# A change to a kernel

A Trainium2 kernel in raw Bass. Each change is traced through the code before it is run; then its result is given, and at the end why.

## The inputs

The reference program's inputs, by name, type and shape:

~~~text
x: float32 [50000, 256]
src: int32 [12500]
dst: int32 [12500]
L0_gnn_W: float32 [256, 8, 32]
L0_gnn_att_src: float32 [8, 32]
L0_gnn_att_dst: float32 [8, 32]
L0_gnn_bias: float32 [256]
L1_gnn_thetas: float32 [3, 256, 256]
L1_gnn_phis: float32 [3, 256, 256]
L1_gnn_gammas: float32 [3, 256]
L1_gnn_betas: float32 [3, 256]
~~~

## The kernel

This version passes the check below. Parts that the changes do not touch are left out, as marked.

~~~python
from contextlib import ExitStack
import struct
import concourse.bass as bass
from concourse import mybir
from concourse.alu_op_type import AluOpType as ALU
ACT = mybir.ActivationFunctionType
AX = mybir.AxisListType
F32 = mybir.dt.float32
I32 = mybir.dt.int32
P = 128
N = 50000
E = 12500
D = 256
H = 8
HD = D // H
L = 3
G = 4
SUP = G * P
NS = -(-E // SUP)
EP = NS * SUP
NC = EP // P
EPS = 1e-5
# ... lines 23 to 35 left out
NB = P // H
BQ = EP // NB
assert NB * BQ == EP
PR = 10
PG = N // (P * PR)
PTAIL = N - PG * P * PR
PRE_RING = 4
# ... lines 43 to 46 left out
def gnn(nc, x, src, dst, w, att_src, att_dst, bias, theta_t, phi_t, gammas, betas, out):
    ctx = ExitStack()
    with ctx:
        def sem(name):
            return ctx.enter_context(nc.semaphore(name))
        def sb(name, shape, dt=F32):
            return ctx.enter_context(nc.sbuf_tensor(name, shape, dt))
# ... lines 54 to 57 left out
        slot_dram = nc.dram_tensor("slot_of", (P * (-(-N // P)), 1), I32).ap()
        score_dram = nc.dram_tensor("scores", (H, EP), F32).ap()
        alpha_dram = nc.dram_tensor("alphas", (H, EP), F32).ap()
        xd_dram = nc.dram_tensor("x_dst", (EP, D), F32).ap()
        x1_dram = nc.dram_tensor("x1", (N, D), F32).ap()
        x1s_dram = nc.dram_tensor("x1_src", (EP, D), F32).ap()
        agg_dram = [nc.dram_tensor(f"agg{l}", (EP, D), F32).ap() for l in range(L - 1)]
        big = sb("big", [P, NS * 2 * SUP])
        ARENA = 21504
        arena = sb("arena", [P, ARENA])
        def part_of(lo, n, rows=P):
            assert lo + n <= ARENA
            return arena[0:rows, lo:lo + n]
        ident = sb("ident", [P, P])
        shift_down = sb("shift_down", [P, P])
# ... lines 73 to 78 stand in the diff
        w_sb = sb("w_sb", [P, 2, D])
        v_att = sb("v_att", [P, 2, 2, H])
        gb = sb("gb", [P, 2, L, 2])
        eps_b = sb("eps_b", [P, 1])
        idx = sb("idx", [P, 6, NC], I32)
        slot_of_pos = sb("slot_of_pos", [P, NC], I32)
        slot = sb("slot", [P, NC], I32)
# ... lines 86 to 91 stand in the diff
        s_params = sem("params")
        s_bias = sem("bias")
        s_signs = sem("signs")
        s_sign_col = sem("sign_col")
# ... lines 96 to 100 left out
        s_masks = sem("masks")
# ... lines 102 to 104 left out
        s_idx = sem("idx")
        s_weights = sem("weights")
        s_theta = sem("theta")
        s_phi = sem("phi")
# ... lines 109 to 114 stand in the diff
        s_pre_stat = sem("pre_stat")
        s_pre_mv = sem("pre_mv")
        s_pre_std = sem("pre_std")
        s_pre_newton = sem("pre_newton")
        s_pre_shift = sem("pre_shift")
# ... lines 120 to 126 left out
        s_score = sem("score")
# ... lines 128 to 133 left out
        s_soft = sem("soft")
        s_soft_flags = sem("soft_flags")
        s_soft_rows = sem("soft_rows")
        s_soft_cols = sem("soft_cols")
        s_soft_exp = sem("soft_exp")
        s_alpha = sem("alpha")
# ... lines 140 to 145 stand in the diff
        s_x1_stat = sem("x1_stat")
        s_x1_mv = sem("x1_mv")
        s_x1_std = sem("x1_std")
        s_x1_newton = sem("x1_newton")
        s_x1_shift = sem("x1_shift")
# ... lines 151 to 153 left out
        s_conv_got = [sem(f"conv_got_{b}") for b in range(3)]
        s_x1s_stored = [sem(f"x1s_stored_{b}") for b in range(3)]
# ... lines 156 to 163 left out
        s_conv_summed = sem("conv_summed")
        s_conv_ends = sem("conv_ends")
# ... lines 166 to 212 left out
        rows_in = part_of(0, 4096).rearrange("p (b a g f) -> p b a g f", b=2, a=2, g=G)
        turned = part_of(4096, 4096).rearrange("p (b a j q) -> p b a j q", b=2, a=2, j=2)
        pre = part_of(8192, PRE_RING * PR * D).rearrange("p (b r f) -> p b r f", b=PRE_RING, r=PR)
        stat = sb("stat", [P, 2, PR, 6])
        mv = sb("mv", [P, 2, PR, 2])
        std = sb("std", [P, 2, PR])
        inv = sb("inv", [P, PRE_RING, PR])
        step = sb("step", [P, PR])
        shift = sb("shift", [P, PRE_RING, PR])
        score = sb("score", [H, 2, SUP])
        h_big = big[:, :].rearrange("p (t j q) -> p t j q", t=NS, j=2)
        x1_big = big[:, :].rearrange("p (t g f) -> p t g f", t=NS, g=G)
        sm, nx = [part_of(LISTS + i * BQ, BQ) for i in range(2)]
        sc, neg_s, neg_n, fw, bw = [part_of(i * BQ, BQ) for i in range(5)]
        soft_col = sb("soft_col", [P, 4])
        soft_row = sb("soft_row", [1, 4, P])
# ... lines 229 to 235 stand in the diff
        stat1 = sb("stat1", [P, 2, G, 6])
        mv1 = sb("mv1", [P, 2, G, 2])
        std1 = sb("std1", [P, 2, G])
        inv1 = sb("inv1", [P, 2, G])
        step1 = sb("step1", [P, G])
        shift1 = sb("shift1", [P, 2, G])
        RC = 3
        conv_in = part_of(0, 6144).rearrange("p (b a g f) -> p b a g f", b=RC, a=2, g=G)
        far_t = part_of(6144, 2048).rearrange("p (b j q) -> p b j q", b=2, j=2)
# ... lines 245 to 251 stand in the diff
        mask_n = part_of(16896, 1024).rearrange("p (b q) -> p b q", b=2)
        part = sb("part", [P, 2, 2, NS])
# ... lines 254 to 257 left out
        y_tile = part_of(0, DENSE_RING * PR * D).rearrange("p (b r f) -> p b r f", b=DENSE_RING, r=PR)
        fin_x = part_of(10240, 2048).rearrange("p (b g f) -> p b g f", b=2, g=G)
        fin_rows = part_of(12288, 2048).rearrange("p (b g f) -> p b g f", b=2, g=G)
        fin_t = part_of(14336, 2048).rearrange("p (b j q) -> p b j q", b=2, j=2)
        unused = part_of(16384, PR * D).rearrange("p (r f) -> p r f", r=PR)
        c_rows = part_of(18944, D)
# ... lines 264 to 266 left out
        msq = sb("msq", [P, DENSE_RING, PR])
        def in_steps(stages, count):
            for s in range(count + max(lag for lag, _ in stages)):
                for lag, f in stages:
                    if 0 <= s - lag < count:
                        f(s - lag)
        def node_rows(g):
            if g == PG:
                return slice(PG * P * PR, N), PTAIL, 1
            return slice(g * P * PR, (g + 1) * P * PR), P, PR
        def setup_pool(pl):
            pl.memset(sort_buf[0], PAD_KEY).then_inc(s_key_pad, 1)
            pl.memset(ident[:, :], 0.0).then_inc(s_const, 1)
            pl.memset(signs[:, :, :], 1.0).then_inc(s_const, 1)
            pl.wait_ge(s_const, 2)
            pl.affine_select(out=ident[:, :], in_=ident[:, :], compare_op=ALU.not_equal, fill=1.0, base=0,
                             pattern=[[-1, P]], channel_multiplier=1).then_inc(s_const, 1)
# ... lines 284 to 288 left out
                flip(2 + b, 4 << b, 1 << b, 3 << b)
            flip(8, P, P // 2, P)
# ... lines 291 to 301 stand in the diff
                             pattern=[[-1, P]], channel_multiplier=1).then_inc(s_const, 1)
# ... lines 303 to 309 stand in the diff
                sp.dma_start(ids_i[0:IDP, k, :], ids[0:E].rearrange("(p q) -> p q", q=IDC)).then_inc(s_ids, 16)
            sp.dma_start(rbias[:, :], bias.partition_broadcast(P)).then_inc(s_bias, 16)
# ... lines 312 to 318 left out
            sp.wait_ge(s_const, CONST)
            sp.dma_start(slot_dram.rearrange("(p r) c -> p (r c)", p=P), slot_fill).then_inc(s_slot_init, 16)
        PARAMS = 6 * 16
        def keys_dve(v):
            v.wait_ge(s_ids, 32)
# ... lines 324 to 342 left out
        def sort_dve(v):
# ... lines 344 to 349 left out
            def flip_free(k):
                nonlocal n
                a = sort_buf[cur].rearrange("p (l q) -> p l q", l=2)
                v.tensor_tensor(a, a, signs[:, k, :].unsqueeze(1).to_broadcast([P, 2, P]), ALU.mult).then_inc(s_sort, 1)
# ... lines 354 to 424 left out
        def sort_pe(pe):
# ... lines 426 to 429 left out
            for i, (n, cur) in enumerate(SORT_MARKS):
                pe.wait_ge(s_sort, n)
                for k in range(2):
                    pe.transpose(turned_keys[i % 2][:, k * P:(k + 1) * P], sort_buf[cur][:, k * P:(k + 1) * P], ident[:, :]).then_inc(s_sort_turned, 1)
        def lists_dve(v):
# ... lines 435 to 454 left out
            v.scalar_tensor_tensor(end_id, cont[:, :, 1:P + 1], float(SKIP), ext[:, :, 1:P + 1], ALU.mult, ALU.add).then_inc(s_lists, 1)
            v.tensor_scalar(s_mask[:, 0, :], cont[:, 1, 0:P], BIG, -BIG, ALU.mult, ALU.add).then_inc(s_masks, 1)
            v.tensor_scalar(s_mask[:, 1, :], cont[:, 1, 1:P + 1], -1.0, 1.0, ALU.mult, ALU.add).then_inc(s_masks, 1)
            v.wait_ge(s_lists_turned, 6)
            quad = bank[0].rearrange("p (i q) -> p i q", q=P)
            v.tensor_scalar(idx[:, D_DST:S_SRC + 1, :], quad[:, 0:2, 0:NC], -1.0, float(N - 1), ALU.add, ALU.min).then_inc(s_idx, 1)
            v.tensor_scalar(idx[:, D_SRC:S_DST + 1, :], quad[:, 2:4, 0:NC], float(N - 1), None, ALU.min).then_inc(s_idx, 1)
            v.tensor_scalar(idx[:, D_END:S_END + 1, :], bank[1].rearrange("p (i q) -> p i q", q=P)[:, 0:2, 0:NC], -1.0, None, ALU.add).then_inc(s_idx, 1)
        def lists_pe(pe):
            pe.wait_ge(s_const, CONST)
            pe.wait_ge(s_decoded, 8)
            pe.matmul(bank[7][:, 8:10], shift_down[:, :], ext[:, :, P], start=True, stop=True).then_inc(s_edge_cols, 1)
            pe.matmul(bank[7][:, 10:12], shift_up[:, :], ext[:, :, 1], start=True, stop=True).then_inc(s_edge_cols, 1)
            for k in range(2):
                pe.transpose(bank[0][:, k * P:(k + 1) * P], ext[:, k, 1:P + 1], ident[:, :]).then_inc(s_lists_turned, 1)
            for k in range(2):
                pe.transpose(bank[0][:, (2 + k) * P:(3 + k) * P], low_f[:, k, :], ident[:, :]).then_inc(s_lists_turned, 1)
            pe.wait_ge(s_lists, 1)
            for k in range(2):
                pe.transpose(bank[1][:, k * P:(k + 1) * P], end_id[:, k, :], ident[:, :]).then_inc(s_lists_turned, 1)
# ... lines 475 to 484 left out
        def soft_masks_sync(sp):
# ... lines 486 to 488 left out
            for flat, tile in ((same_dram, sm), (next_dram, nx)):
                for h in range(H):
                    sp.dma_start(tile[h * NB:(h + 1) * NB, :], flat.rearrange("(b q) -> b q", q=BQ)).then_inc(s_soft_in, 16)
        def weights_dve(v):
# ... lines 493 to 498 left out
                v.wait_ge(s_weights, n)
            for a in range(2):
# ... lines 501 to 506 stand in the diff
            for c in range(NC):
# ... lines 508 to 516 stand in the diff
            if u:
                a.wait_ge(s_pre_stored[b], 16 * u)
            a.dma_start(pre[0:p, b, 0:r, :], x[rows, :].rearrange("(p r) f -> p r f", r=r)).then_inc(s_pre_x[b], 16)
        def pre_store(a, g):
            rows, p, r = node_rows(g)
            b = g % PRE_RING
            a.wait_ge(s_pre_normed, g + 1)
# ... lines 524 to 536 stand in the diff
            m.then_inc(s_pre_stat, 1)
            v.wait_ge(s_pre_stat, g + 1)
            if g > 1:
                v.wait_ge(s_pre_std, g - 1)
            for n in range(r):
                m = v.bn_aggr(mv[0:p, e, n, :], stat[0:p, e, n, :])
            m.then_inc(s_pre_mv, 1)
        def pre_std(a, g):
# ... lines 545 to 547 left out
            if g > 1:
                a.wait_ge(s_pre_newton, 4 * (g - 1))
            a.activation(std[0:p, e, 0:r], mv[0:p, e, 0:r, 1], ACT.Sqrt, bias=eps_b[0:p, :]).then_inc(s_pre_std, 1)
# ... lines 551 to 574 stand in the diff
            m.then_inc(s_pre_normed, 1)
        def gat_pool(pl):
            pl.wait_ge(s_idx, 3)
            for t in range(NS):
# ... lines 579 to 582 left out
                for a, k in ((1, D_DST), (0, D_SRC)):
                    for g in range(G):
                        pl.indirect_dma_start(rows_in[:, par, a, g, :], None, x[:, :],
                                              bass.IndirectOffsetOnAxis(ap=idx[:, k, t * G + g:t * G + g + 1], axis=0)).then_inc(s_row_got[par], 16)
        def gat_pe(pe):
            pe.wait_ge(s_weights, 8)
            pe.wait_ge(s_idx, 3)
            def turn(t):
# ... lines 591 to 598 left out
            def products(t):
                par = t % 2
                pe.wait_ge(s_row_kept, 4 * t + 4)
                if t:
                    pe.wait_ge(s_score, t)
# ... lines 604 to 614 left out
        def gat_keep(a, t):
# ... lines 616 to 619 left out
            for n in range(4):
                a.wait_ge(s_row_turned, 4 * t + n + 1)
                a.activation(turned[:, par, 1 - n // 2, n % 2, :], bank[n], ACT.Copy).then_inc(s_row_kept, 1)
        def gat_keep_h(a, t):
            for j in range(2):
                a.wait_ge(s_h_done, 2 * t + j + 1)
                a.activation(h_big[:, t, j, :], bank[5 + j], ACT.Identity, bias=bias_t[:, j:j + 1]).then_inc(s_h_kept, 1)
        def gat_score(v, t):
# ... lines 628 to 631 left out
            v.tensor_copy(score[:, par, :], bank[4][0:H, :]).then_inc(s_score, 1)
        def xd_store(sp, t):
            sp.wait_ge(s_row_got[t % 2], 128 * (t // 2 + 1))
            sp.dma_start(xd_dram[t * SUP:(t + 1) * SUP, :].rearrange("(g p) f -> p g f", p=P), rows_in[:, t % 2, 1, :, :]).then_inc(s_xd_stored[t % 2], 16)
        def score_store(sp, t):
            sp.wait_ge(s_score, t + 1)
            sp.dma_start(score_dram[:, t * SUP:(t + 1) * SUP], score[:, t % 2, :]).then_inc(s_score_stored[t % 2], 16)
        def soft_flags_dve(v):
            v.wait_ge(s_soft_in, 2 * H * 16)
            for par in range(2):
                v.wait_ge(s_xd_stored[par], 16 * (NS // 2 + 1 - par))
            v.tensor_scalar(neg_s, sm, BIG, -BIG, ALU.mult, ALU.add).then_inc(s_soft_flags, 1)
            v.tensor_scalar(neg_n, nx, BIG, -BIG, ALU.mult, ALU.add).then_inc(s_soft_flags, 1)
            v.tensor_reduce(soft_col[:, 2:3], sm, AX.X, ALU.min).then_inc(s_soft_flags, 1)
            v.tensor_reduce(soft_col[:, 3:4], nx, AX.X, ALU.min).then_inc(s_soft_flags, 1)
            v.wait_ge(s_soft_flags, 4)
# ... lines 648 to 659 stand in the diff
                sp.wait_ge(s_score_stored[par], 16 * (NS // 2 + 1 - par))
            for par in range(2):
                sp.wait_ge(s_xd_stored[par], 16 * (NS // 2 + 1 - par))
            sp.dma_start(sc, score_dram.rearrange("h (b q) -> (h b) q", q=BQ)).then_inc(s_scores_in, 16)
        def soft_scans(v, step_no, fold, gate_s, gate_n, value, first):
            v.tensor_tensor_scan(fw, gate_s, value, first[0], fold, step_no).then_inc(s_soft, 1)
# ... lines 666 to 684 stand in the diff
            v.scalar_tensor_tensor(sc, sc, SLOPE, sc, ALU.mult, ALU.max).then_inc(s_leaky, 1)
            v.wait_ge(s_leaky, 1)
            soft_scans(v, ALU.max, ALU.add, neg_s, neg_n, sc, (-BIG, -BIG))
        def soft_max_2(v):
            soft_carry_dve(v, 0, 4, 0, ALU.add, ALU.max, 0)
        def soft_max_3(v):
            soft_cols_dve(v, 0, 0)
            soft_scans(v, ALU.max, ALU.add, neg_s, neg_n, sc, (carry_col[:, 0:1], carry_col[:, 1:2]))
            v.wait_ge(s_soft, 7)
            v.tensor_tensor(fw, fw, bw, ALU.max).then_inc(s_soft, 1)
            v.wait_ge(s_soft, 8)
            v.tensor_tensor(sc, sc, fw, ALU.subtract).then_inc(s_soft, 1)
        def soft_exp_act(a):
            a.wait_ge(s_soft, 9)
            a.activation(sc, sc, ACT.Exp).then_inc(s_soft_exp, 1)
        def soft_sum_1(v):
            v.wait_ge(s_soft_exp, 1)
            v.wait_ge(s_soft, 9)
# ... lines 703 to 705 left out
        def soft_sum_3(v):
            soft_cols_dve(v, 9, 2)
            soft_scans(v, ALU.add, ALU.mult, sm, nx, sc, (carry_col[:, 0:1], carry_col[:, 1:2]))
            v.wait_ge(s_soft, 16)
            v.tensor_tensor(fw, fw, sc, ALU.subtract).then_inc(s_soft, 1)
            v.wait_ge(s_soft, 17)
            v.scalar_tensor_tensor(fw, fw, 1e-16, bw, ALU.add, ALU.add).then_inc(s_soft, 1)
            v.wait_ge(s_soft, 18)
            v.reciprocal(bw, fw).then_inc(s_soft, 1)
            v.wait_ge(s_soft, 19)
            v.tensor_tensor(sc, sc, bw, ALU.mult).then_inc(s_alpha, 1)
        def alpha_sync(sp):
            sp.wait_ge(s_alpha, 1)
            sp.dma_start(alpha_dram.rearrange("h (b q) -> (h b) q", q=BQ), sc).then_inc(s_alpha_stored, 16)
            sp.wait_ge(s_alpha_stored, 16)
        def msg_load(sp, t):
            b = t % MR
            if t == 0:
# ... lines 724 to 743 stand in the diff
                if t:
                    v.wait_ge(s_num, 2 * t)
# ... lines 746 to 752 stand in the diff
                v.wait_ge(s_num_turned, t + 1)
                v.scalar_tensor_tensor(x1_big[:, t, :, :], ps[:, 2 * par:2 * par + 2, :].rearrange("p b (s f) -> p (b s) f", f=D), 0.0,
                                       xd[:, t % MR, :, :], ALU.max, ALU.add).then_inc(s_x1_sum, 1)
                v.wait_ge(s_x1_sum, t + 1)
                for n in range(G):
# ... lines 758 to 762 left out
                for n in range(G):
                    m = v.bn_aggr(mv1[:, par, n, :], stat1[:, par, n, :])
# ... lines 765 to 787 stand in the diff
                if t > 1:
                    pe.wait_ge(s_x1_sum, t - 1)
                for g in range(G):
                    for j in range(2):
# ... lines 792 to 798 stand in the diff
                a.wait_ge(s_x1_mv, t + 1)
                if t > 1:
                    a.wait_ge(s_x1_newton, 4 * (t - 1))
# ... lines 802 to 808 stand in the diff
                m.then_inc(s_x1_normed, 1)
            in_steps([(0, stds), (1, normed)], NS)
        def x1_pool(pl):
            for b in range(PRE_RING):
                pl.wait_ge(s_pre_stored[b], 16 * len(range(b, PG + 1, PRE_RING)))
            for t in range(NS):
                pl.wait_ge(s_x1_normed, t + 1)
# ... lines 816 to 821 stand in the diff
                sp.dma_start(thp[:, l, 0, :, :], theta_t[l].rearrange("(k p) n -> p k n", p=P)).then_inc(s_theta, 16)
                sp.dma_start(thp[:, l, 1, :, :], phi_t[l].rearrange("(k p) n -> p k n", p=P)).then_inc(s_theta, 16)
        def theta_dve(v):
            v.wait_ge(s_theta, 2 * L * 16)
            for l in range(L):
                v.tensor_tensor(thp[:, l, 1, :, :], thp[:, l, 1, :, :], thp[:, l, 0, :, :], ALU.subtract).then_inc(s_phi, 1)
        turn_bank = [bank[0], bank[1]]
        far_bank = [bank[2], bank[3]]
        near_bank = [bank[4], bank[5]]
        row_bank = [bank[6], bank[7]]
        def half(j, t):
            return h_big[:, t, j, :]
# ... lines 834 to 837 left out
        def ring_before(b, l, t):
            return l * len(range(b, NS, RC)) + t // RC
        def conv_sync(sp, l):
            def masks(t):
                if l == 0 and t == 0:
                    for k in range(PRE_RING):
                        sp.wait_ge(s_pre_stored[k], 16 * len(range(k, PG + 1, PRE_RING)))
                if l or t > 1:
# ... lines 846 to 859 stand in the diff
                sp.sem_inc(s_agg_ready, 1)
            if l == 0:
                for b in range(RC):
                    sp.wait_ge(s_x1s_stored[b], 16 * len(range(b, NS, RC)))
                sp.sem_inc(s_x1s_ready, 1)
        def first_pool(pl):
            for t in range(NS):
                b = t % RC
                if t >= RC:
                    pl.wait_ge(s_x1s_stored[b], 16 * (t // RC))
                    pl.wait_ge(s_conv_turned, turns_before(0, t - RC + 1))
                for a, k in ((1, S_DST), (0, S_SRC)):
                    for g in range(G):
                        pl.indirect_dma_start(conv_in[:, b, a, g, :], None, x1_dram[:, :],
                                              bass.IndirectOffsetOnAxis(ap=idx[:, k, t * G + g:t * G + g + 1], axis=0)).then_inc(s_conv_got[b], 16)
        def later_pool(pl, l):
# ... lines 876 to 884 stand in the diff
                                          bass.IndirectOffsetOnAxis(ap=slot[:, t * G + g:t * G + g + 1], axis=0)).then_inc(s_far_got[b], 16)
        def conv_pe(pe, l):
            if l == 0:
                pe.wait_ge(s_phi, L)
                pe.wait_ge(s_x1_sum, NS)
            def turn(t):
                b = t % RC
                if l == 0:
                    pe.wait_ge(s_conv_got[b], 128 * (t // RC + 1))
                else:
                    pe.wait_ge(s_far_got[b], 64 * (ring_before(b, l - 1, t) + 1))
                for n in range(4 if l == 0 else 2):
# ... lines 897 to 900 left out
                    for g in range(G):
                        m = pe.transpose(turn_bank[j][:, g * P:(g + 1) * P], conv_in[:, b, a, g, j * P:(j + 1) * P], ident[:, :])
                    m.then_inc(s_conv_turned, 1)
            def products(t):
                tl, par = l * NS + t, t % 2
                for j in range(2):
                    pe.wait_ge(s_conv_kept, turns_before(l, t) + 2)
                    if tl:
                        pe.wait_ge(s_conv_scan, 2 * tl - 1 + j)
# ... lines 910 to 912 left out
                for j in range(2):
                    if l == 0:
                        pe.wait_ge(s_conv_kept, turns_before(l, t) + 4)
# ... lines 916 to 922 stand in the diff
            def rows(t):
                tl = l * NS + t
                pe.wait_ge(s_conv_ends, 2 * tl + 2)
                for b in range(2):
                    if tl:
                        pe.wait_ge(s_agg_kept, 2 * tl - 1 + b)
                    for g in range(2 * b, 2 * b + 2):
                        for k in range(2):
                            m = pe.transpose(row_bank[b][:, (g % 2) * D + k * P:(g % 2) * D + (k + 1) * P], half(k, t)[:, g * P:(g + 1) * P], ident[:, :])
                    m.then_inc(s_agg_turned, 1)
            in_steps([(0, turn), (1, products)] + ([(2, rows)] if l < L - 1 else []), NS)
        def conv_act(a, l):
            if l:
                a.wait_ge(s_bn_ready, l)
            def keep(t):
                tl, par = l * NS + t, t % 2
                if t > 1:
                    a.wait_ge(s_far_done, 2 * tl - 2)
                    a.wait_ge(s_near_done, 2 * tl - 2)
                if l == 0:
                    for n in range(4):
# ... lines 944 to 949 stand in the diff
                        a.activation(far_t[:, par, j, :], turn_bank[j], ACT.Relu, scale=bn_scale[:, j:j + 1], bias=bn_shift[:, j:j + 1]).then_inc(s_conv_kept, 1)
                    for j in range(2):
                        a.activation(near_t[:, par, j, :], half(j, t), ACT.Relu, scale=bn_scale[:, j:j + 1], bias=bn_shift[:, j:j + 1]).then_inc(s_near_kept, 1)
            def squares(t):
                tl = l * NS + t
                for j in range(2):
                    a.wait_ge(s_conv_ends, 2 * tl + j + 1)
                    if tl or j:
                        a.wait_ge(s_conv_squared, 2 * tl + j)
                    a.activation(sq, half(j, t), ACT.Square, accum_out=part[:, 1, j, t:t + 1]).then_inc(s_conv_squared, 1)
            def keep_rows(t):
                tl, par = l * NS + t, t % 2
                if tl > 1:
                    a.wait_ge(s_agg_stored[par], 16 * tiles_before(par, l, t))
                for b in range(2):
                    a.wait_ge(s_agg_turned, 2 * tl + b + 1)
                    a.activation(agg_rows[:, par, 2 * b:2 * b + 2, :].rearrange("p g f -> p (g f)"), row_bank[b], ACT.Copy).then_inc(s_agg_kept, 1)
            in_steps([(0, keep), (2, squares)] + ([(3, keep_rows)] if l < L - 1 else []), NS)
        def conv_dve(v, l):
            for t in range(NS):
                tl, par = l * NS + t, t % 2
                v.wait_ge(s_conv_mask[par], 32 * (tiles_before(par, l, t) + 1))
                for j in range(2):
                    v.wait_ge(s_far_done, 2 * tl + j + 1)
                    initial = runmax[:, 1 - par, j, SUP - 1:SUP] if t else 0.0
                    v.tensor_tensor_scan(runmax[:, par, j, :], mask[:, par, :], far_bank[j], initial, ALU.add, ALU.max).then_inc(s_conv_scan, 1)
# ... lines 976 to 985 stand in the diff
        def norm_dve(v, l):
            v.wait_ge(s_conv_squared, 2 * NS * (l + 1))
# ... lines 988 to 993 left out
            s(v.tensor_reduce(tot[:, :, :], part[:, :, :, :], AX.X, ALU.add))
# ... lines 995 to 999 left out
            s(v.reciprocal(bn[:, 3, :], bn[:, 3, :]))
            s(v.scalar_tensor_tensor(bn[:, 4, :], bn[:, 3, :], -0.5, bn[:, 3, :], ALU.mult, ALU.mult))
            s(v.tensor_scalar(bn[:, 2, :], bn[:, 2, :], EPS, None, ALU.add))
# ... lines 1003 to 1011 left out
        def last_state_dve(v):
# ... lines 1013 to 1019 left out
            v.tensor_copy(c_rows[:, :], bank[6][:, 0:D]).then_inc(s_c_steps, 1)
            v.wait_ge(s_c_steps, 4)
            v.tensor_reduce(cmean[:, 0:1], c_rows[:, :], AX.X, ALU.add).then_inc(s_c_steps, 1)
            v.wait_ge(s_c_steps, 5)
            v.tensor_scalar(cmean[:, 1:2], cmean[:, 0:1], -1.0 / D, None, ALU.mult).then_inc(s_c_steps, 1)
            v.wait_ge(s_c_steps, 6)
            v.tensor_scalar(c_rows[:, :], c_rows[:, :], cmean[:, 1:2], None, ALU.add).then_inc(s_c_steps, 1)
            v.wait_ge(s_c_steps, 7)
        def last_state_pe(pe):
            for j in range(2):
                pe.wait_ge(s_c_steps, 2 + j)
                pe.matmul(bank[6][:, j * P:(j + 1) * P], cmat[:, :], ident[:, :], start=True, stop=True).then_inc(s_c_turned, 1)
        def final_sync(sp):
            sp.wait_ge(s_conv_squared, 2 * NS * L)
            for t in range(NS):
# ... lines 1035 to 1037 left out
                sp.dma_start(fin_x[:, par, :, :], x1s_dram[t * SUP:(t + 1) * SUP, :].rearrange("(g p) f -> p g f", p=P)).then_inc(s_fin_x[par], 16)
        def final_act(a):
            a.wait_ge(s_bn_ready, L)
            for t in range(NS):
                if t > 1:
                    a.wait_ge(s_fin_rows, t - 1)
                for j in range(2):
                    a.activation(fin_t[:, t % 2, j, :], half(j, t), ACT.Relu, scale=bn_scale[:, j:j + 1], bias=bn_shift[:, j:j + 1]).then_inc(s_state, 1)
# ... lines 1046 to 1081 left out
        def dense_sync(sp):
# ... lines 1083 to 1089 left out
            def store(g):
# ... lines 1091 to 1097 left out
        def dense_dve(v):
            def add(g):
# ... lines 1100 to 1103 left out
                v.tensor_tensor(y, y, c_rows[0:p, :].unsqueeze(1).to_broadcast([p, r, D]), ALU.add).then_inc(s_dense_y, 1)
            def normed(g):
                rows, p, r = node_rows(g)
                b = g % DENSE_RING
                i, d, var = inv[0:p, g % 2, 0:r], step[0:p, 0:r], msq[0:p, b, 0:r]
                v.wait_ge(s_dense_std, g + 1)
                v.reciprocal(i, std[0:p, g % 2, 0:r]).then_inc(s_dense_newton, 1)
# ... lines 1111 to 1113 left out
                v.scalar_tensor_tensor(d, var, EPS, d, ALU.add, ALU.mult).then_inc(s_dense_newton, 1)
                v.wait_ge(s_dense_newton, 4 * g + 3)
                v.scalar_tensor_tensor(i, d, 1.5, i, ALU.add, ALU.mult).then_inc(s_dense_newton, 1)
# ... lines 1117 to 1122 left out
        def dense_act(a):
            for g in range(PG + 1):
# ... lines 1125 to 1137 left out
                a.activation(std[0:p, g % 2, 0:r], msq[0:p, b, 0:r], ACT.Sqrt, bias=eps_b[0:p, :]).then_inc(s_dense_std, 1)
        EARLY = NS
        @block.sync
        def _(sp):
# ... lines 1142 to 1152 left out
            in_steps([(0, lambda t: msg_load(sp, t))], NS)
            for l in range(L):
# ... lines 1155 to 1158 left out
        def _(pool):
# ... lines 1160 to 1164 left out
            for l in range(1, L):
                later_pool(pool, l)
# ... lines 1167 to 1172 stand in the diff
            act.wait_ge(s_params, PARAMS)
            def pre_turnover(g):
# ... lines 1175 to 1192 left out
            for l in range(L):
                conv_act(act, l)
                norm_act(act, l)
            final_act(act)
# ... lines 1197 to 1206 stand in the diff
                if t:
                    pre_finish(dve, t - 1)
# ... lines 1209 to 1277 left out
~~~

## The check

Each version is built for the chip and then run in the instruction-level simulator with its race detector on. The run must end, and the outputs must be finite and agree with the reference within bounds. A version can fail by a data race, a semaphore race, a deadlock, NaN or inf, wrong values, a read of memory that it has not written, or a refusal by the build. The simulator fills memory that was never written with NaN and refuses most reads of bytes that still belong to an earlier tile. The race detector takes semaphore waits and drains, with what follows from them, as order. Queue order serves between TensorE's matmuls and transposes, except in the row-tile case below; on another engine it does not order a compute instruction's write after an earlier compute instruction's read, whatever the distance. It also counts as data races, when nothing orders them, two engines on one PSUM bank and 32-partition quadrant, reads included; two matmuls from different row tiles of one tiling mode into one bank and quadrant; and two Pool instructions in which different Q7 cores both read or both write the same 16 partitions, the cores being counted from each operand's start partition. A wait on an engine's compute instruction covers its earlier compute instructions. Most reads of SBUF or PSUM bytes last written under another tensor's name are refused, padding included.

## Change 1, to the kernel above

~~~diff
--- before.py
+++ after.py
@@ -73,6 +73,7 @@
         shift_up = sb("shift_up", [P, P])
         center = sb("center", [P, 2, D])
         ones = sb("ones", [P, P])
+        head_of = sb("head_of", [H, 2, P])
         sign_col = sb("sign_col", [P, 8])
         rbias = sb("rbias", [P, D])
         bias_t = sb("bias_t", [P, 2])
@@ -86,6 +87,11 @@
         D_DST, S_SRC, D_SRC, S_DST, D_END, S_END = range(6)
         ps = ctx.enter_context(nc.psum_tensor("ps", [P, 8, 512], F32))
         bank = [ps[:, i, :] for i in range(8)]
+        rbias_ps = bank[7][:, 2 * P:2 * P + D]
+        recip_ps = bank[7][:, 16:16 + PR]
+        offset_ps = bank[7][:, 32:32 + PR]
+        recip1_ps = bank[7][:, 48:48 + G]
+        offset1_ps = bank[7][:, 64:64 + G]
         s_const = sem("const")
         s_key_pad = sem("key_pad")
         s_ids = sem("ids")
@@ -109,6 +115,7 @@
         s_slot_init = sem("slot_init")
         s_slot_put = sem("slot_put")
         s_slot_got = sem("slot_got")
+        s_slot_late = sem("slot_late")
         s_rbias = sem("rbias")
         s_pre_x = [sem(f"pre_x_{b}") for b in range(PRE_RING)]
         s_pre_sum = sem("pre_sum")
@@ -140,6 +147,8 @@
         s_alpha_stored = sem("alpha_stored")
         s_msg_in = [sem(f"msg_in_{b}") for b in range(3)]
         s_msg = sem("msg")
+        s_al_in = [sem(f"al_in_{b}") for b in range(3)]
+        s_al = sem("al")
         s_num = sem("num")
         s_num_turned = sem("num_turned")
         s_x1_sum = sem("x1_sum")
@@ -229,7 +238,8 @@
         carry_row = sb("carry_row", [1, 2, P + 1])
         carry_col = sb("carry_col", [P, 2])
         MR = 3
-        al = part_of(0, MR * 1024).rearrange("p (b j q) -> p b j q", b=MR, j=2)
+        al = part_of(0, MR * 512, H).rearrange("p (b q) -> p b q", b=MR)
+        al_ps = ps[:, 4:6, :]
         xd = part_of(3072, MR * 1024).rearrange("p (b g f) -> p b g f", b=MR, g=G)
         same_b = part_of(6144, MR * 512).rearrange("p (b q) -> p b q", b=MR)
         num = part_of(8192, 2048).rearrange("p (b j q) -> p b j q", b=2, j=2)
@@ -245,7 +255,6 @@
         near_t = part_of(8192, 2048).rearrange("p (b j q) -> p b j q", b=2, j=2)
         agg_rows = part_of(10240, 2048).rearrange("p (b g f) -> p b g f", b=2, g=G)
         runmax = part_of(12288, 2048).rearrange("p (b j q) -> p b j q", b=2, j=2)
-        summed = part_of(14336, 1024).rearrange("p (j q) -> p j q", j=2)
         sq = part_of(15360, 512)
         thp = part_of(18432, 3072).rearrange("p (l a k f) -> p l a k f", l=L, a=2, k=2)
         mask = part_of(15872, 1024).rearrange("p (b q) -> p b q", b=2)
@@ -291,11 +300,17 @@
             for t, v in ((shift_down, 0.0), (shift_up, 0.0), (ones, 1.0), (eps_b, EPS)):
                 pl.memset(t[:, :], v).then_inc(s_const, 1)
             pl.memset(center[:, :, :], -1.0 / D).then_inc(s_const, 1)
+            pl.memset(head_of[:, :, :], 1.0).then_inc(s_const, 1)
             pl.memset(slot_fill, ZERO_SLOT).then_inc(s_const, 1)
             pl.iota(slot_of_pos[:, :], pattern=[[P, NC]], base=0, channel_multiplier=1).then_inc(s_const, 1)
             for r in range(2):
                 pl.memset(carry_row[:, r, :], 0.0).then_inc(s_const, 1)
-            pl.wait_ge(s_const, 12)
+            pl.wait_ge(s_const, 13)
+            pl.affine_select(out=head_of[:, :, :], in_=head_of[:, :, :], compare_op=ALU.is_ge, fill=0.0, base=0,
+                             pattern=[[P, 2], [1, P]], channel_multiplier=-HD).then_inc(s_const, 1)
+            pl.wait_ge(s_const, 14)
+            pl.affine_select(out=head_of[:, :, :], in_=head_of[:, :, :], compare_op=ALU.is_ge, fill=0.0, base=HD - 1,
+                             pattern=[[-P, 2], [-1, P]], channel_multiplier=HD).then_inc(s_const, 1)
             pl.affine_select(out=shift_down[:, :], in_=shift_down[:, :], compare_op=ALU.not_equal, fill=1.0, base=1,
                              pattern=[[-1, P]], channel_multiplier=1).then_inc(s_const, 1)
             pl.affine_select(out=shift_up[:, :], in_=shift_up[:, :], compare_op=ALU.not_equal, fill=1.0, base=-1,
@@ -303,7 +318,7 @@
             for k in range(2):
                 pl.affine_select(out=center[:, k, :], in_=center[:, k, :], compare_op=ALU.not_equal, fill=1.0 - 1.0 / D, base=k * P,
                                  pattern=[[-1, D]], channel_multiplier=1).then_inc(s_const, 1)
-        CONST = 16
+        CONST = 19
         SIGNS = 9
         def setup_sync(sp):
             for k, ids in enumerate((dst, src)):
@@ -501,6 +516,12 @@
                 for k in range(2):
                     s(v.tensor_tensor(watt, w_sb[:, k, :], att[:, a, :], ALU.mult))
                     s(v.tensor_reduce(v_att[:, a, k, :], watt.rearrange("p (h d) -> p h d", h=H), AX.X, ALU.add))
+        SLOTS_SOFT = 5
+        SLOTS_X1 = 12
+        SLOTS_EARLY = SLOTS_SOFT + SLOTS_X1
+        def slot_lookup(pl, c, signal):
+            pl.indirect_dma_start(slot[:, c:c + 1], None, slot_dram[:, :],
+                                  bass.IndirectOffsetOnAxis(ap=idx[:, S_DST, c:c + 1], axis=0)).then_inc(signal, 16)
         def slots_pool(pl):
             pl.wait_ge(s_idx, 3)
             pl.wait_ge(s_slot_init, 16)
@@ -508,9 +529,8 @@
                 pl.indirect_dma_start(slot_dram[:, :], bass.IndirectOffsetOnAxis(ap=idx[:, S_END, c:c + 1], axis=0),
                                       slot_of_pos[:, c:c + 1], None, bounds_check=N - 1, oob_is_err=False).then_inc(s_slot_put, 16)
             pl.wait_ge(s_slot_put, 16 * NC)
-            for c in range(NC):
-                pl.indirect_dma_start(slot[:, c:c + 1], None, slot_dram[:, :],
-                                      bass.IndirectOffsetOnAxis(ap=idx[:, S_DST, c:c + 1], axis=0)).then_inc(s_slot_got, 16)
+            for c in range(SLOTS_SOFT * G):
+                slot_lookup(pl, c, s_slot_got)
         def pre_load(a, g):
             rows, p, r = node_rows(g)
             b, u = g % PRE_RING, g // PRE_RING
@@ -524,13 +544,13 @@
             a.dma_start(x1_dram[rows, :].rearrange("(p r) f -> p r f", r=r), pre[0:p, b, 0:r, :]).then_inc(s_pre_stored[b], 16)
         def rbias_dve(v):
             v.wait_ge(s_bias, 16)
-            v.tensor_scalar(rbias[:, :], rbias[:, :], 0.0, None, ALU.max).then_inc(s_rbias, 1)
+            v.tensor_scalar(rbias_ps, rbias[:, :], 0.0, None, ALU.max).then_inc(s_rbias, 1)
             v.wait_ge(s_rbias, 1)
         def pre_stats(v, g):
             rows, p, r = node_rows(g)
             b, u, e = g % PRE_RING, g // PRE_RING, g % 2
             v.wait_ge(s_pre_x[b], 16 * (u + 1))
-            v.tensor_tensor(pre[0:p, b, 0:r, :], pre[0:p, b, 0:r, :], rbias[0:p, :].unsqueeze(1).to_broadcast([p, r, D]), ALU.add).then_inc(s_pre_sum, 1)
+            v.tensor_tensor(pre[0:p, b, 0:r, :], pre[0:p, b, 0:r, :], rbias_ps[0:p, :].unsqueeze(1).to_broadcast([p, r, D]), ALU.add).then_inc(s_pre_sum, 1)
             v.wait_ge(s_pre_sum, g + 1)
             for n in range(r):
                 m = v.bn_stats(stat[0:p, e, n, :], pre[0:p, b, n, :])
@@ -551,24 +571,23 @@
         def pre_finish(v, g):
             rows, p, r = node_rows(g)
             b, e = g % PRE_RING, g % 2
-            i, d, var = inv[0:p, b, 0:r], step[0:p, 0:r], mv[0:p, e, 0:r, 1]
+            near, off, d = recip_ps[0:p, 0:r], offset_ps[0:p, 0:r], step[0:p, 0:r]
             v.wait_ge(s_pre_std, g + 1)
             if g >= PRE_RING:
                 v.wait_ge(s_pre_normed, g - PRE_RING + 1)
-            v.reciprocal(i, std[0:p, e, 0:r]).then_inc(s_pre_newton, 1)
+            v.reciprocal(near, std[0:p, e, 0:r]).then_inc(s_pre_newton, 1)
             v.wait_ge(s_pre_newton, 4 * g + 1)
-            v.scalar_tensor_tensor(d, i, -0.5, i, ALU.mult, ALU.mult).then_inc(s_pre_newton, 1)
+            v.scalar_tensor_tensor(d, mv[0:p, e, 0:r, 1], EPS, near, ALU.add, ALU.mult).then_inc(s_pre_newton, 1)
+            v.scalar_tensor_tensor(off, mv[0:p, e, 0:r, 0], -1.0, near, ALU.mult, ALU.mult).then_inc(s_pre_newton, 1)
             v.wait_ge(s_pre_newton, 4 * g + 2)
-            v.scalar_tensor_tensor(d, var, EPS, d, ALU.add, ALU.mult).then_inc(s_pre_newton, 1)
-            v.wait_ge(s_pre_newton, 4 * g + 3)
-            v.scalar_tensor_tensor(i, d, 1.5, i, ALU.add, ALU.mult).then_inc(s_pre_newton, 1)
+            v.scalar_tensor_tensor(d, d, -0.5, near, ALU.mult, ALU.mult).then_inc(s_pre_newton, 1)
             v.wait_ge(s_pre_newton, 4 * g + 4)
-            v.scalar_tensor_tensor(shift[0:p, b, 0:r], mv[0:p, e, 0:r, 0], -1.0, i, ALU.mult, ALU.mult).then_inc(s_pre_shift, 1)
-            v.wait_ge(s_pre_shift, g + 1)
+            v.scalar_tensor_tensor(inv[0:p, b, 0:r], d, 1.5, near, ALU.add, ALU.mult).then_inc(s_pre_shift, 1)
+            v.scalar_tensor_tensor(shift[0:p, b, 0:r], d, 1.5, off, ALU.add, ALU.mult).then_inc(s_pre_shift, 1)
         def pre_norm(a, g):
             rows, p, r = node_rows(g)
             b = g % PRE_RING
-            a.wait_ge(s_pre_shift, g + 1)
+            a.wait_ge(s_pre_shift, 2 * g + 2)
             for n in range(r):
                 o = pre[0:p, b, n, :]
                 m = a.activation(o, o, ACT.Identity, scale=inv[0:p, b, n:n + 1], bias=shift[0:p, b, n:n + 1])
@@ -648,12 +667,13 @@
             v.tensor_scalar(soft_col[:, 0:2], soft_col[:, 2:4], BIG, -BIG, ALU.mult, ALU.add).then_inc(s_soft_flags, 1)
             v.wait_ge(s_soft_flags, 5)
         def soft_flags_pe(pe):
+            pe.wait_ge(s_score, NS)
             pe.wait_ge(s_soft_flags, 5)
             for k in range(4):
-                pe.transpose(bank[7][0:1, k * P:(k + 1) * P], soft_col[:, k:k + 1], ident[:, :]).then_inc(s_soft_rows, 1)
+                pe.transpose(bank[4][0:1, k * P:(k + 1) * P], soft_col[:, k:k + 1], ident[:, :]).then_inc(s_soft_rows, 1)
         def soft_rows_dve(v):
             v.wait_ge(s_soft_rows, 4)
-            v.tensor_copy(soft_row[:, :, :], bank[7][0:1, :].rearrange("p (k q) -> p k q", k=4)).then_inc(s_soft_flags, 1)
+            v.tensor_copy(soft_row[:, :, :], bank[4][0:1, :].rearrange("p (k q) -> p k q", k=4)).then_inc(s_soft_flags, 1)
             v.wait_ge(s_soft_flags, 6)
         def soft_in_sync(sp):
             for par in range(2):
@@ -666,19 +686,19 @@
             v.tensor_tensor_scan(bw[:, ::-1], gate_n[:, ::-1], value[:, ::-1], first[1], fold, step_no).then_inc(s_soft, 1)
         def soft_carry_pe(pe, at, rows_before, cols_before):
             pe.wait_ge(s_soft, at + 2)
-            pe.transpose(bank[7][0:1, 0:P], fw[:, BQ - 1:BQ], ident[:, :]).then_inc(s_soft_rows, 1)
-            pe.transpose(bank[7][0:1, P:2 * P], bw[:, 0:1], ident[:, :]).then_inc(s_soft_rows, 1)
+            pe.transpose(bank[4][0:1, 0:P], fw[:, BQ - 1:BQ], ident[:, :]).then_inc(s_soft_rows, 1)
+            pe.transpose(bank[4][0:1, P:2 * P], bw[:, 0:1], ident[:, :]).then_inc(s_soft_rows, 1)
             pe.wait_ge(s_soft, at + 4)
-            pe.transpose(bank[7][:, 256:257], carry_row[:, 0, 0:P], ident[0:1, 0:1]).then_inc(s_soft_cols, 1)
-            pe.transpose(bank[7][:, 257:258], carry_row[:, 1, 1:P + 1], ident[0:1, 0:1]).then_inc(s_soft_cols, 1)
+            pe.transpose(bank[4][:, 256:257], carry_row[:, 0, 0:P], ident[0:1, 0:1]).then_inc(s_soft_cols, 1)
+            pe.transpose(bank[4][:, 257:258], carry_row[:, 1, 1:P + 1], ident[0:1, 0:1]).then_inc(s_soft_cols, 1)
         def soft_carry_dve(v, at, rows_before, cols_before, fold, merge, gate):
             v.wait_ge(s_soft_rows, rows_before + 2)
-            v.tensor_tensor_scan(carry_row[:, 0, 1:P + 1], soft_row[:, gate, :], bank[7][0:1, 0:P], 0.0, fold, merge).then_inc(s_soft, 1)
-            v.tensor_tensor_scan(carry_row[:, 1, 0:P][:, ::-1], soft_row[:, gate + 1, :][:, ::-1], bank[7][0:1, P:2 * P][:, ::-1],
+            v.tensor_tensor_scan(carry_row[:, 0, 1:P + 1], soft_row[:, gate, :], bank[4][0:1, 0:P], 0.0, fold, merge).then_inc(s_soft, 1)
+            v.tensor_tensor_scan(carry_row[:, 1, 0:P][:, ::-1], soft_row[:, gate + 1, :][:, ::-1], bank[4][0:1, P:2 * P][:, ::-1],
                                  0.0, fold, merge).then_inc(s_soft, 1)
         def soft_cols_dve(v, at, cols_before):
             v.wait_ge(s_soft_cols, cols_before + 2)
-            v.tensor_copy(carry_col[:, :], bank[7][:, 256:258]).then_inc(s_soft, 1)
+            v.tensor_copy(carry_col[:, :], bank[4][:, 256:258]).then_inc(s_soft, 1)
             v.wait_ge(s_soft, at + 5)
         def soft_max_1(v):
             v.wait_ge(s_scores_in, 16)
@@ -724,20 +744,22 @@
                 sp.wait_ge(s_logits, NS)
                 sp.wait_ge(s_h_done, 2 * NS)
             if t >= MR:
+                sp.wait_ge(s_al, 2 * (t - MR) + 2)
+            sp.dma_start(al[:, b, :], alpha_dram[:, t * SUP:(t + 1) * SUP]).then_inc(s_al_in[b], 16)
+            if t >= MR:
                 sp.wait_ge(s_num, 2 * (t - MR) + 2)
-            for j in range(2):
-                sp.dma_start(al[:, b, j, :], alpha_dram[4 * j:4 * j + 4, t * SUP:(t + 1) * SUP].unsqueeze(1).to_broadcast([4, HD, SUP])).then_inc(s_msg_in[b], 16)
             sp.dma_start(same_b[:, b, :], same_dram[t * SUP:(t + 1) * SUP].partition_broadcast(P)).then_inc(s_msg_in[b], 16)
             if t >= MR:
                 sp.wait_ge(s_x1_sum, t - MR + 1)
             sp.dma_start(xd[:, b, :, :], xd_dram[t * SUP:(t + 1) * SUP, :].rearrange("(g p) f -> p g f", p=P)).then_inc(s_msg_in[b], 16)
-        MSG_IN = 4 * 16
+        MSG_IN = 2 * 16
         def msg_dve(v):
             v.wait_ge(s_h_kept, 2 * NS)
             def sums(t):
                 par, b = t % 2, t % MR
                 v.wait_ge(s_msg_in[b], MSG_IN * (t // MR + 1))
-                v.tensor_tensor(al[:, b, :, :], al[:, b, :, :], h_big[:, t, :, :], ALU.mult).then_inc(s_msg, 1)
+                v.wait_ge(s_al, 2 * t + 2)
+                v.tensor_tensor(al_ps, al_ps, h_big[:, t, :, :], ALU.mult).then_inc(s_msg, 1)
                 v.wait_ge(s_msg, t + 1)
                 if t > 1:
                     v.wait_ge(s_num_turned, t - 1)
@@ -746,7 +768,7 @@
                 else:
                     v.wait_ge(s_pre_stored[0], 16 * len(range(0, PG + 1, PRE_RING)))
                 for j in range(2):
-                    v.tensor_tensor_scan(num[:, par, j, :], same_b[:, b, :], al[:, b, j, :],
+                    v.tensor_tensor_scan(num[:, par, j, :], same_b[:, b, :], al_ps[:, j, :],
                                          num[:, 1 - par, j, SUP - 1:SUP] if t else 0.0, ALU.mult, ALU.add).then_inc(s_num, 1)
             def rows(t):
                 par = t % 2
@@ -765,23 +787,29 @@
                 m.then_inc(s_x1_mv, 1)
             def finish(t):
                 par = t % 2
-                i, d, var = inv1[:, par, :], step1[:, :], mv1[:, par, :, 1]
+                near, off, d = recip1_ps, offset1_ps, step1[:, :]
                 v.wait_ge(s_x1_std, t + 1)
                 if t > 1:
                     v.wait_ge(s_x1_normed, t - 1)
-                v.reciprocal(i, std1[:, par, :]).then_inc(s_x1_newton, 1)
+                v.reciprocal(near, std1[:, par, :]).then_inc(s_x1_newton, 1)
                 v.wait_ge(s_x1_newton, 4 * t + 1)
-                v.scalar_tensor_tensor(d, i, -0.5, i, ALU.mult, ALU.mult).then_inc(s_x1_newton, 1)
+                v.scalar_tensor_tensor(d, mv1[:, par, :, 1], EPS, near, ALU.add, ALU.mult).then_inc(s_x1_newton, 1)
+                v.scalar_tensor_tensor(off, mv1[:, par, :, 0], -1.0, near, ALU.mult, ALU.mult).then_inc(s_x1_newton, 1)
                 v.wait_ge(s_x1_newton, 4 * t + 2)
-                v.scalar_tensor_tensor(d, var, EPS, d, ALU.add, ALU.mult).then_inc(s_x1_newton, 1)
-                v.wait_ge(s_x1_newton, 4 * t + 3)
-                v.scalar_tensor_tensor(i, d, 1.5, i, ALU.add, ALU.mult).then_inc(s_x1_newton, 1)
+                v.scalar_tensor_tensor(d, d, -0.5, near, ALU.mult, ALU.mult).then_inc(s_x1_newton, 1)
                 v.wait_ge(s_x1_newton, 4 * t + 4)
-                v.scalar_tensor_tensor(shift1[:, par, :], mv1[:, par, :, 0], -1.0, i, ALU.mult, ALU.mult).then_inc(s_x1_shift, 1)
-                v.wait_ge(s_x1_shift, t + 1)
+                v.scalar_tensor_tensor(inv1[:, par, :], d, 1.5, near, ALU.add, ALU.mult).then_inc(s_x1_shift, 1)
+                v.scalar_tensor_tensor(shift1[:, par, :], d, 1.5, off, ALU.add, ALU.mult).then_inc(s_x1_shift, 1)
             in_steps([(2, finish), (0, sums), (1, rows)], NS)
         def msg_pe(pe):
             pe.wait_ge(s_h_kept, 2 * NS)
+            pe.wait_ge(s_const, CONST)
+            def alphas(t):
+                pe.wait_ge(s_al_in[t % MR], 16 * (t // MR + 1))
+                if t:
+                    pe.wait_ge(s_num, 2 * t)
+                for j in range(2):
+                    pe.matmul(al_ps[:, j, :], head_of[:, j, :], al[:, t % MR, :], start=True, stop=True).then_inc(s_al, 1)
             def turn(t):
                 par = t % 2
                 pe.wait_ge(s_num, 2 * t + 2)
@@ -792,7 +820,7 @@
                         m = pe.transpose(bank[2 * par + g // 2][:, (g % 2) * D + j * P:(g % 2) * D + (j + 1) * P],
                                          num[:, par, j, g * P:(g + 1) * P], ident[:, :])
                 m.then_inc(s_num_turned, 1)
-            in_steps([(0, turn)], NS)
+            in_steps([(0, alphas), (1, turn)], NS)
         def msg_act(a):
             def stds(t):
                 par = t % 2
@@ -802,7 +830,7 @@
                 a.activation(std1[:, par, :], mv1[:, par, :, 1], ACT.Sqrt, bias=eps_b[:, :]).then_inc(s_x1_std, 1)
             def normed(t):
                 par = t % 2
-                a.wait_ge(s_x1_shift, t + 1)
+                a.wait_ge(s_x1_shift, 2 * t + 2)
                 for n in range(G):
                     o = x1_big[:, t, n, :]
                     m = a.activation(o, o, ACT.Identity, scale=inv1[:, par, n:n + 1], bias=shift1[:, par, n:n + 1])
@@ -816,6 +844,9 @@
                 for g in range(G):
                     pl.indirect_dma_start(x1_dram[:, :], bass.IndirectOffsetOnAxis(ap=idx[:, D_END, t * G + g:t * G + g + 1], axis=0),
                                           x1_big[:, t, g, :], None, bounds_check=N - 1, oob_is_err=False).then_inc(s_x1_put, 16)
+                if t < 2 * SLOTS_X1:
+                    for c in range(2 * t, 2 * t + 2):
+                        slot_lookup(pl, SLOTS_SOFT * G + c, s_slot_got)
             pl.wait_ge(s_x1_put, 16 * NC)
         def theta_sync(sp):
             for l in range(L):
@@ -846,14 +877,10 @@
                     sp.wait_ge(s_conv_ends, 2 * (l * NS + max(t - 1, 0)))
                 sp.dma_start(mask[:, t % 2, :], neg_dram[t * SUP:(t + 1) * SUP].partition_broadcast(P)).then_inc(s_conv_mask[t % 2], 16)
                 sp.dma_start(mask_n[:, t % 2, :], end_dram[t * SUP:(t + 1) * SUP].partition_broadcast(P)).then_inc(s_conv_mask[t % 2], 16)
-            def keep_near(t):
-                b = t % RC
-                sp.wait_ge(s_conv_got[b], 128 * (t // RC + 1))
-                sp.dma_start(x1s_dram[t * SUP:(t + 1) * SUP, :].rearrange("(g p) f -> p g f", p=P), conv_in[:, b, 0, :, :]).then_inc(s_x1s_stored[b], 16)
             def store(t):
                 sp.wait_ge(s_agg_kept, 2 * (l * NS + t) + 2)
                 sp.dma_start(agg_dram[l][t * SUP:(t + 1) * SUP, :].rearrange("(g p) f -> p g f", p=P), agg_rows[:, t % 2, :, :]).then_inc(s_agg_stored[t % 2], 16)
-            in_steps([(0, masks)] + ([(1, keep_near)] if l == 0 else []) + ([(3, store)] if l < L - 1 else []), NS)
+            in_steps([(0, masks)] + ([(3, store)] if l < L - 1 else []), NS)
             if l < L - 1:
                 for par in range(2):
                     sp.wait_ge(s_agg_stored[par], 16 * tiles_before(par, l + 1, 0))
@@ -876,9 +903,14 @@
             pl.wait_ge(s_agg_ready, l)
             if l == 1:
                 pl.wait_ge(s_x1s_ready, 1)
-                pl.wait_ge(s_slot_got, 16 * NC)
+                pl.wait_ge(s_slot_got, 16 * G * SLOTS_EARLY)
             for t in range(NS):
                 b = t % RC
+                if l == 1 and SLOTS_EARLY + t < NS:
+                    for c in range(G):
+                        slot_lookup(pl, (SLOTS_EARLY + t) * G + c, s_slot_late)
+                if l == 1 and t == SLOTS_EARLY:
+                    pl.wait_ge(s_slot_late, 16 * G * (NS - SLOTS_EARLY))
                 pl.wait_ge(s_conv_turned, turns_before(l, max(t - RC + 1, 0)))
                 for g in range(G):
                     pl.indirect_dma_start(conv_in[:, b, 1, g, :], None, agg_dram[l - 1][:, :],
@@ -916,7 +948,7 @@
                     else:
                         pe.wait_ge(s_near_kept, 2 * (tl - NS) + 2)
                     if tl:
-                        pe.wait_ge(s_conv_summed, 2 * tl - 1 + j)
+                        pe.wait_ge(s_conv_ends, 2 * tl - 1 + j)
                     for k in range(2):
                         m = pe.matmul(near_bank[j], thp[:, l, 1, k, j * P:(j + 1) * P], near_t[:, par, k, :], start=(k == 0), stop=(k == 1))
                     m.then_inc(s_near_done, 1)
@@ -944,6 +976,10 @@
                         a.wait_ge(s_conv_turned, 4 * t + n + 1)
                         kept = (far_t, near_t)[n // 2]
                         a.activation(kept[:, par, n % 2, :], turn_bank[n % 2], ACT.Copy).then_inc(s_conv_kept, 1)
+                        if n == 0:
+                            b = t % RC
+                            a.wait_ge(s_conv_got[b], 128 * (t // RC + 1))
+                            a.dma_start(x1s_dram[t * SUP:(t + 1) * SUP, :].rearrange("(g p) f -> p g f", p=P), conv_in[:, b, 0, :, :]).then_inc(s_x1s_stored[b], 16)
                 else:
                     for j in range(2):
                         a.wait_ge(s_conv_turned, turns_before(l, t) + j + 1)
@@ -976,10 +1012,10 @@
                 for j in range(2):
                     v.wait_ge(s_conv_scan, 2 * tl + j + 1)
                     v.wait_ge(s_near_done, 2 * tl + j + 1)
-                    v.tensor_tensor(summed[:, j, :], runmax[:, par, j, :], near_bank[j], ALU.add).then_inc(s_conv_summed, 1)
+                    v.tensor_tensor(near_bank[j], runmax[:, par, j, :], near_bank[j], ALU.add).then_inc(s_conv_summed, 1)
                 for j in range(2):
                     v.wait_ge(s_conv_summed, 2 * tl + j + 1)
-                    v.scalar_tensor_tensor(half(j, t), summed[:, j, :], 0.0, mask_n[:, par, :], ALU.max, ALU.mult,
+                    v.scalar_tensor_tensor(half(j, t), near_bank[j], 0.0, mask_n[:, par, :], ALU.max, ALU.mult,
                                            accum_out=part[:, 0, j, t:t + 1]).then_inc(s_conv_ends, 1)
                 v.wait_ge(s_conv_ends, 2 * tl + 2)
         BN_STEPS = 12
@@ -1167,6 +1203,7 @@
             final_pool(pool)
         @block.scalar
         def _(act):
+            act.wait_ge(s_ids, 32)
             for g in range(PRE_RING):
                 pre_load(act, g)
             act.wait_ge(s_const, CONST)
@@ -1197,10 +1234,10 @@
             dense_act(act)
         @block.vector
         def _(dve):
-            rbias_dve(dve)
             keys_dve(dve)
             sort_dve(dve)
             lists_dve(dve)
+            rbias_dve(dve)
             weights_dve(dve)
             for t in range(NS):
                 gat_score(dve, t)
~~~

### Trace

1. Hunks in order.
- `head_of` [8, 2, 128] is a new SBUF tensor.
- Views of bank 7: `rbias_ps` cols 256:512, `recip_ps` 16:26, `offset_ps` 32:42, `recip1_ps` 48:52, `offset1_ps` 64:68.
- New semaphores: `s_slot_late`, `s_al_in[3]`, `s_al`.
- `al` shrinks to 8 partitions of arena 0:1536; `al_ps` is banks 4 and 5. `summed` goes.
- Setup adds one memset and two `affine_select`; CONST goes 16 to 19.
- Slot lookups are split 20 / 48 / 32.
- `rbias_dve` writes PSUM and moves after `lists_dve`.
- `pre_finish` and `finish` are rewritten, with shift counts doubled.
- Softmax PE/DVE traffic moves from bank 7 to bank 4.
- Message load and sums go through a matmul.
- `keep_near` moves from SP to ACT.
- The near sum is done in place in `near_bank`.
- ACT waits on `s_ids`.

2. Space. In bytes per partition: big 102400 + arena 86016 = 188416. Matrices ident, two shifts, center, ones: 4096, giving 192512. sign_col, rbias, bias_t, w_sb, v_att, gb, eps_b add 3292: 195804. idx and both slot tensors 3200: 199004. stat through shift 1080: 200084. score 4096, soft_col 16, soft_row 2048, carries 1040: 207284. The stat1 group 368, part 400, msq at most 160: 208212. `head_of` 1024 gives 209236. The Trainium skill's SBUF page puts usable space near 208 KiB, so about 3,600 remain. The remaining tensors of the left-out lines (`bn`, `tot` and others) cannot be totalled; the printed ones fit.

3. CONST. ident, signs, ident select make 3; four memsets 7, center 8, head_of 9, slot_fill 10, iota 11, carry_row 13. `pl.wait_ge(s_const, 13)` matches. The selects give 14 and 15, the shifts 17, center 19. The second select waits for 14, so the in-place pair is ordered. Values: the first keeps 128j + p - 32h >= 0, the second keeps 31 - 128j - p + 32h >= 0. Exactly h = (128j + p) // 32 stays 1.

4. `rbias_ps`. Does PE touch bank 7 when DVE writes it? `lists_pe` writes bank 7 cols 8:12, then the six transposes; `lists_dve` waits `s_lists_turned, 6`, which covers them. The printed gat code uses banks 0-3, 4, 5, 6. Softmax has left bank 7, so `pre_stats` reads between softmax steps meet no PE write there. The PE's next printed bank 7 use is conv `rows`, behind `s_conv_ends`. `pre_stats` takes `pre` from SBUF and only `rbias_ps` from PSUM: one PSUM tensor input, legal.

5. `pre_finish` arithmetic: near = 1/std; d = (var + EPS) near; off = -mean near; d = -0.5 d near; inv = (d + 1.5) near; shift = (d + 1.5) off. This is the old Newton step. Each instruction has one PSUM input, writes are fp32. Counts for g = 0: reciprocal 1, d 2, off 3, second d 4; waits 1, 2, 4. For g = 39: 157, 158, 160. The final pair gives `s_pre_shift` 2g + 2, the value ACT awaits.

6. The trailing `wait_ge(s_pre_shift, g + 1)` is gone. Does the next `reciprocal(near, ...)` overwrite `recip_ps` while inv of the previous group reads it? DVE queue order does not serve. Printed loop: `pre_finish(dve, t - 1)` once per t. A `pre_stats` must run for each further group, and its `v.wait_ge(s_pre_sum, g + 1)` waits for a DVE instruction issued after the previous finish, covering those reads. The call site of `pre_stats` is in left-out lines; one call per turn, on either side of the finish, falls between two finishes. Nothing printed contradicts it. The same wait covers `step` and `offset_ps`.

7. `finish(t)` has the same question, and its order is printed: `[(2, finish), (0, sums), (1, rows)]`. Between finish(t) and finish(t+1) stand sums(t+2) with `wait_ge(s_msg, t + 3)` and rows(t+1). Last trips: step 24 runs finish(22), sums(24), rows(23); step 25 finish(23), rows(24); step 26 finish(24). Between finish(23) and finish(24), rows(24) waits `s_x1_sum, 25`, a later DVE instruction. Closed at every trip. `inv1[par]` is guarded by `s_x1_normed, t - 1`; ACT waits 2t + 2.

8. Softmax in bank 4. Last score read: `tensor_copy(score...)` raises `s_score`; PE waits NS = 25 before the first softmax transpose. Afterwards the handshakes are unchanged, only the bank differs. ACT's bank 5 and 6 reads are other banks.

9. Alphas. The matmul has K = 8 on partitions 0:8 for both operands, N = 512, one bank per j: legal. The arena cells at 0:1536 held `sc` and `neg_s`; `alpha_sync` waits for `s_alpha_stored`, and DVE's reads precede `s_alpha`. The chain alpha DMA, SP wait, al DMA, `s_al_in` also orders PE after DVE's last bank 4 reads; `s_h_kept` orders it after ACT's bank 5 reads.

10. Trips and cycles. PE: alphas(0), alphas(1), turn(0), alphas(2), turn(1). alphas(1) waits `s_num` 2 from sums(0), which needs only `s_al` 2. sums(1) needs `s_al` 4; rows(0) needs turn(0), issued after alphas(1). alphas(3) needs load 3, where SP waits `s_al` 2, then `s_num` 2, then `s_x1_sum` 1 for xd; all are met by then. Load 4 sits behind rows(0), already past on DVE when sums(3) is met. Last: alphas(24) waits `s_num` 48, raised by sums(23). No cycle.

11. Is bank 4 or 5 shared at one time? DVE's product waits `s_al, 2t + 2`; PE's next write waits `s_num, 2t`, raised by the second scan over bank 5. `turn` writes banks 0-3. `MSG_IN` is now 32, for same_b and xd; round two of each is issued only after the DVE that waited on round one. `s_al_in` has one DMA per round, reissued after `s_al`. The scan has SBUF `same_b` and PSUM `al_ps`.

12. Slots. Columns 0:20 in `slots_pool`; x1_pool t = 0..23 gives 20:68; `s_slot_got` reaches 16 * 68, the awaited total. Late: t = 0..7 gives 68:100, 32 DMAs, total 512 = 16 * 4 * 8, awaited at t = 17, before column 68 is first used. `s_slot_put` was waited on earlier for all puts.

13. `x1s` store on ACT: it waits `s_conv_got[b], 128 * (t // RC + 1)` before the DMA. For t = 3, `first_pool` waits `s_x1s_stored[0], 16` and the turns before refilling. SP still waits all 25 stores before `s_x1s_ready`.

14. Near sum in place. `tensor_tensor(near_bank[j], runmax..., near_bank[j])` has one PSUM input. The next PE write waits `s_conv_ends, 2 * tl - 1 + j`, exactly the count of tile tl - 1's half j, so the second read is covered. DVE for tl - 1 needs nothing of tile tl: no cycle. The bank 4/5 handover from the message phase is closed by `s_x1_sum, NS`.

15. ACT's `s_ids, 32`: SP's id DMAs come from `setup_sync` and wait on nothing of ACT that is printed.

16. Weighing. No fault is found. The riskiest new access is the overwrite of `recip_ps` by the next group's reciprocal after the removed wait, closed by `v.wait_ge(s_pre_sum, g + 1)`; its twin in `finish` is closed by `s_msg` and `s_x1_sum`. What remains open is the SBUF total and the exact place of `pre_stats`. The forecast is a pass.

Verdict before the run: it passes the check (chance of passing: 80 in 100).

### Result

The version passed the check. It also gave the right result on a Trainium2 chip.

## Why change 1 passed

A near version failed with a data race:

~~~text
PsumBankConflict: PSUM bank conflict (core 0): DVE WRITE(ps) and the earlier PE WRITE(ps) both use PSUM bank 7, partitions 0-31, and nothing orders them: the earlier instruction is PE instruction #8 and engine DVE is only synchronized with PE instructions through #0.
Prior Instruction I-12633 :  PE Matmult out=[dt.float32@ps_set+3591:[[4096, 128], [1, 1]]] in=[dt.float32@ident_set:[[128, 1], [1, 1]], dt.float32@arena_set+4332:[[21504, 1], [1, 128]]] start_tensor_calc=True stop_tensor_calc=True is_transpose=True tile_size=(32, 128) tile_position=(0, 0)  update:S[sign_col]++1
[cut]
~~~

From that version to this one:

~~~diff
--- before.py
+++ after.py
@@ -1235,8 +1235,8 @@
         @block.vector
         def _(dve):
-            rbias_dve(dve)
             keys_dve(dve)
             sort_dve(dve)
             lists_dve(dve)
+            rbias_dve(dve)
             weights_dve(dve)
             for t in range(NS):
~~~

The easiest break was `rbias_ps`, which moves a DVE write into PSUM bank 7 while TensorE still does setup work there. In the near version `rbias_dve` opened the DVE stream, behind only `v.wait_ge(s_bias, 16)`, a DMA semaphore.

The message names that DVE write's bank and PE instruction #8, a transpose raising `sign_col`. Its output offset 3591 is 7*512 + 7, column 7 of bank 7, while `rbias_ps` is columns 256:512. The columns are disjoint, but the check counts one bank and quadrant as a conflict, and DVE was synchronized with PE only "through #0". The PSUM page of the Trainium skill also guards by bank and quadrant, not by address.

In the passing order `rbias_dve` follows `lists_dve`, whose `v.wait_ge(s_lists_turned, 6)` waits for the last transpose of `lists_pe`. A wait on an engine's compute instruction covers its earlier compute instructions (the check's rule), so it covers the two `s_edge_cols` matmuls into bank 7 and, likely, the sign transposes, whose lines are left out. Afterwards softmax uses bank 4, and PE's next printed use of bank 7 is conv `rows`. The near order was not run on a chip.

The trace in hindsight. The forecast was right. Step 4 decided it: it named `s_lists_turned, 6` as the line ahead of the `rbias_ps` write. It listed only the `lists_pe` writes, since the `sign_col` transposes stand in left-out lines. Two phrases are loose, without effect on the verdict: in step 5 `reciprocal` has no PSUM input, so "one" should read "at most one", and in step 10 sums(0) needs more than `s_al` 2, since it also waits on `s_msg_in[0]` and `s_pre_stored[0]`.

Step 6 partly guessed: the calls of `pre_stats` are left out, so "falls between two finishes" was assumed. Step 15 leaned on left-out waits too. Step 16 ranked `recip_ps` as riskiest, while the near run failed at `rbias_ps`, already closed in step 4. The pass settles that the SBUF total fits and that the detector found no unordered reuse of `recip_ps`; the correct chip output is a separate result.

To carry over. When a vector result moves from SBUF into a PSUM bank, list the TensorE and ScalarE instructions, setup transposes and reads included, that touch any column of that bank and quadrant, and find the wait or drain that orders the new write and its reads against them.
